# A change to a kernel

A Trainium2 kernel in Tile. Each change is traced through the code before it is run; then its result is given, and at the end why.

## The inputs

From the reference program:

~~~python
kernel_name = 'mk_seq_preln_d2_jaxref_r4_9938b0'
~~~

The reference program's inputs, by name, type and shape:

~~~text
L0_attn_x: float32 [4, 1024, 256]
L0_attn_W_qkv: float32 [256, 768]
L0_attn_W_out: float32 [256, 256]
L0_ffn_gate_w: float32 [256, 8]
L0_ffn_gate_b: float32 [8]
L0_ffn_rw1: float32 [8, 256, 512]
L0_ffn_rb1: float32 [8, 512]
L0_ffn_rw2: float32 [8, 256, 512]
L0_ffn_rb2: float32 [8, 512]
L0_ffn_rw3: float32 [8, 512, 256]
L0_ffn_rb3: float32 [8, 256]
L0_ffn_sw1: float32 [2, 256, 512]
L0_ffn_sb1: float32 [2, 512]
L0_ffn_sw2: float32 [2, 256, 512]
L0_ffn_sb2: float32 [2, 512]
L0_ffn_sw3: float32 [2, 512, 256]
L0_ffn_sb3: float32 [2, 256]
L1_attn_wq: float32 [256, 256]
L1_attn_bq: float32 [256]
L1_attn_wk: float32 [256, 256]
L1_attn_bk: float32 [256]
L1_attn_wv: float32 [256, 256]
L1_attn_bv: float32 [256]
L1_attn_wo: float32 [256, 256]
L1_attn_bo: float32 [256]
L1_attn_gamma: float32 [256]
L1_attn_beta: float32 [256]
L1_ffn_gate_w: float32 [256, 8]
L1_ffn_experts: float32 [8, 256, 256]
~~~

## The kernel

This version passes the check below. Parts that the changes do not touch are left out, as marked.

~~~python
from contextlib import ExitStack
import concourse.bass as bass
import concourse.tile as tile
from concourse import mybir
from concourse._compat import with_exitstack
from concourse.masks import make_identity
F32 = mybir.dt.float32
F32R = mybir.dt.float32r
BF16 = mybir.dt.bfloat16
I32 = mybir.dt.int32
U32 = mybir.dt.uint32
AF = mybir.ActivationFunctionType
ALU = mybir.AluOpType
AX = mybir.AxisListType
PSUM = bass.MemoryType.PSUM
P = 128
D = 256
NB = 4
S = 1024
NT = NB * S // P
UT = 4
UN = UT * P
NU = NT // UT
H = 16
DH = 16
WIN = 64
E = 8
FF = 512
NF = FF // P
CAP = S // E
# ... lines 31 to 67 left out
):
    nc = tc.nc
    mm = nc.tensor.matmul
# ... lines 71 to 80 left out
    def mm_on(*args, **kw):
        return on_tensor(nc.tensor.matmul, *args, **kw)
    def turn_on(*args, **kw):
        return on_tensor(nc.tensor.transpose, *args, **kw)
    const = ctx.enter_context(tc.tile_pool(name="const", bufs=1))
    small = ctx.enter_context(tc.tile_pool(name="small", bufs=3))
    work = ctx.enter_context(tc.tile_pool(name="work", bufs=3))
    banks = ctx.enter_context(ExitStack())
    sets = {}
    def open_banks(**sizes):
        banks.close()
        sets.clear()
        for name, n in sizes.items():
            sets[name] = banks.enter_context(
                tc.tile_pool(name=f"ps_{name}", bufs=n, space=PSUM)
            )
    def open_pairs():
        open_banks(two=3, acc=1, misc=1)
    def two_banks():
        return sets["two"].tile([P, 1024], F32, tag="two", name="two")
# ... lines 101 to 106 left out
        two = two_banks()
# ... lines 108 to 112 left out
    open_banks(one=7, acc=1)
    def one_bank():
        if "one" in sets:
            return lone_bank("one")
        turns.append(0)
        return acc_bank() if len(turns) % 2 else misc_bank()
    turns = []
    x_rows = x_in.rearrange("b s d -> (b s) d")
    out_rows = out.rearrange("b s d -> (b s) d")
    x_t = []
# ... lines 123 to 126 left out
    ident = const.tile([P, P], F32, tag="ident", name="ident")
# ... lines 128 to 137 left out
        base=-DH,
        pattern=[[-32, 4], [0, 32]],
        channel_multiplier=1,
    )
    minus_row = const.tile([P, 1], F32, tag="minus_row", name="minus_row")
    nc.vector.tensor_reduce(minus_row, dsel, AX.X, ALU.max, negate=True)
# ... lines 144 to 150 left out
    first_w.append(first_pool.tile([P, NF, D], F32, name="first2"))
# ... lines 152 to 173 left out
        for kc in range(2):
# ... lines 175 to 180 left out
        for kc in range(2):
# ... lines 182 to 191 left out
        rows = slice(0, 32 * len(tokens))
# ... lines 193 to 195 left out
        rows = slice(0, 32 * n)
# ... lines 197 to 260 left out
    with ExitStack() as lc:
        wpool = lc.enter_context(tc.tile_pool(name="a0_w", bufs=1))
        pool = lc.enter_context(tc.tile_pool(name="a0", bufs=2))
        ST = S // P
        LAG = 2
# ... lines 266 to 270 left out
        with tc.tile_pool(name="a0_raw", bufs=1) as rpool:
# ... lines 272 to 318 left out
        for n, row in enumerate((minus_row, first_row)):
# ... lines 320 to 486 left out
        def weigh(i: int):
# ... lines 488 to 514 left out
            for ab in range(2):
                heads = pt[:, 2 * ab : 2 * ab + 2].rearrange("p r g o c -> p (r g) o c")
                for h in range(2):
                    rows = slice(WIN * h, WIN * h + WIN)
                    for o in range(2):
                        part = heads[rows, :, o]
                        if o == h:
                            nc.gpsimd.affine_select(
                                out=part, in_=part, compare_op=ALU.is_ge, fill=0.0,
                                base=0, pattern=[[0, 8], [1, WIN]], channel_multiplier=-1,
# ... lines 525 to 527 left out
                        else:
                            nc.gpsimd.affine_select(
                                out=part, in_=part, compare_op=ALU.is_ge, fill=0.0,
                                base=-1, pattern=[[0, 8], [-1, WIN]], channel_multiplier=1,
# ... lines 532 to 573 left out
        AHEAD = 3
        EARLY = NT - UT - 4
        job, middle, late = [], [], []
# ... lines 577 to 596 left out
        def end_ffn():
# ... lines 598 to 600 left out
            unit = shared_steps(E, first_w, 0, glu, lambda f: glu[:, f, :])
# ... lines 602 to 623 left out
        for _ in project(0):
# ... lines 625 to 639 left out
        for i in range(NT + LAG + 2):
            last, m = i - LAG, i + AHEAD
# ... lines 642 to 660 left out
            if middle:
                next(middle[0])
                late.append(middle.pop())
            if AHEAD <= m - 1 < NT:
# ... lines 665 to 671 left out
            if 0 <= last < NT:
                sums(last, pts.pop(last), oT_ps)
                oTs[last] = work.tile([P, 512], F32, tag="oT", name="oT0", bufs=2)
                nc.scalar.copy(oTs[last], oT_ps)
        for _ in early_job:
            pass
        in_turn.clear()
        open_pairs()
    def paced(ins, other):
        tc.add_manual_dep(
            ins,
            other.name,
            mybir.DependencyInfo(mybir.DependencyClass.Sync, mybir.DependencyReason.DATA),
            reason="pace",
        )
# ... lines 687 to 696 stand in the diff
    expert_no_i = fpool.tile([P, E], I32, name="expert_no_i")
# ... lines 698 to 720 stand in the diff
    ffn0 = ExitStack()
    with ExitStack() as lc:
        wpool = ffn0.enter_context(tc.tile_pool(name="f0_w", bufs=1))
        spool = ffn0.enter_context(tc.tile_pool(name="f0_s", bufs=1))
        pool = ffn0.enter_context(tc.tile_pool(name="f0", bufs=2))
        f0pool = pool
# ... lines 727 to 743 left out
        for k in range(2):
            t = pool.tile([P, D], F32, tag="yr0", name="sb3_k", bufs=7)
# ... lines 746 to 752 left out
        nc.gpsimd.iota(down_i, pattern=[[-1, E]], base=E, channel_multiplier=0)
# ... lines 754 to 757 left out
        nc.gpsimd.affine_select(
            out=before_m, in_=before_m, compare_op=ALU.is_ge, fill=0.0,
            base=-1, pattern=[[1, P]], channel_multiplier=-1,
# ... lines 761 to 764 left out
        nc.gpsimd.iota(full_i, pattern=[[P, NT]], base=0, channel_multiplier=0)
# ... lines 766 to 780 left out
        def choose():
            def t2(name):
                return small.tile([P, NT, 1], F32, tag=f"{name}_g", name=name)
# ... lines 784 to 814 left out
        def shared(e: int, weights, u: int):
            glu = f0pool.tile([P, NF, UN], F32, tag="glu", name="glu")
            return shared_steps(
                e, weights, u, glu,
                lambda f: f0pool.tile([P, UN], F32, tag="act", name="act", bufs=3),
# ... lines 820 to 841 left out
        for _ in range(2):
            for done in shared(E, first_w, next(first_units)):
                keep(done, 1)
        ps = one_bank()
# ... lines 846 to 869 left out
        tiles = wpool.tile([P, 2, E], F32, name="tiles")
# ... lines 871 to 948 left out
        for job in todo:
# ... lines 950 to 1001 left out
        def up(xbT, ws, nt: int, n: int):
# ... lines 1003 to 1005 left out
            for f0 in range(0, NF, fs):
# ... lines 1007 to 1018 left out
                for ff in range(fs):
                    f = f0 + ff
                    act = pool.tile([P, BT], F32, tag="act", name="act_b", bufs=3)
                    nc.scalar.activation(
# ... lines 1023 to 1025 left out
                        bias=b_blk[0][:, f, n : n + 1],
# ... lines 1027 to 1062 left out
        last = None
        for m, (t0, nt, n) in enumerate(order):
            ws, b3_t, _ = ahead
# ... lines 1066 to 1072 left out
            last = glu, ws[2], b3_t, t0, nt
# ... lines 1074 to 1079 left out
    def wait(n: int):
        for _ in range(n):
            yield 0
    def gate_steps(i0: int, i1: int, bank, lag: int):
        std = small.tile([P, NT], F32, tag="std", name="std")
        nc.scalar.activation(std[:, i0:i1], mv_all[:, i0:i1, 1], AF.Sqrt, bias=eps_t)
        yield from wait(lag)
        nc.vector.reciprocal(rstd_all[:, i0:i1], std[:, i0:i1])
        yield from wait(lag)
# ... lines 1089 to 1101 left out
        yield from wait(2 * lag)
        xTs = []
        for j in range(0, i1 - i0, 2):
            pair = xns[j : j + 2]
            ps = bank()
            for h, xn in enumerate(pair):
                for kc in range(2):
                    c = (2 * h + kc) * P
                    turn_on(ps[:, c : c + P], xn[:, kc * P : (kc + 1) * P], ident)
            xT = gpool.tile([P, 4, P], F32, tag="xTg", name="xTg")
            n = 2 * len(pair)
            nc.scalar.copy(xT[:, :n, :].rearrange("p k t -> p (k t)"), ps[:, : n * P])
            xTs += [xT[:, 2 * h : 2 * h + 2, :] for h in range(len(pair))]
            yield 1
        yield from wait(lag)
        across = gates_across(bank(), gw1, [lambda kc, xT=xT: xT[:, kc, :] for xT in xTs])
        yield 1
        yield from wait(lag)
        nc.vector.tensor_scalar(
            gates[:, i0:i1, :],
            gates_down(bank(), across, i1 - i0),
            CLIP,
            None,
            ALU.max,
# ... lines 1126 to 1213 stand in the diff
        top_v = pool.tile([P, 4, 8], F32, tag="top_v", name="top_v", bufs=1)
        top_i = pool.tile([P, 4, 8], U32, tag="top_i", name="top_i", bufs=1)
        top_f = pool.tile([P, 4, 8], F32, tag="top_f", name="top_f", bufs=1)
        rounds = CAP // 8
        def of_round(k: int):
            return slice(32 * (k // 4), 32 * (k // 4) + 32), k % 4
        last = []
        def behind(do, *args, **kw):
            with ExitStack() as order:
                for ins in last:
                    order.enter_context(tc.issue_after(ins))
                last[:] = [do(*args, **kw).ins]
        for k in range(rounds):
            q, a = of_round(k)
            behind(nc.vector.max, out=top_v[q, a, :], in_=cur[q, a, :])
            yield 0
            if k + 1 < rounds:
                q1, a1 = of_round(k + 1)
                behind(
                    nc.vector.match_replace,
                    out=cur[q1, a1, :], in_to_replace=top_v[q, a, :], in_values=cur[q, a, :],
                    imm_value=-1.0,
                )
                yield 0
            if (k + 1) % (rounds // parts):
                continue
            part = (k + 1) * parts // rounds - 1
            rows = slice(part * P // parts, (part + 1) * P // parts)
            for a in range(4):
                behind(
                    nc.vector.max_index,
                    out=top_i[rows, a, :], in_max=top_v[rows, a, :], in_values=cur[rows, a, :],
                )
# ... lines 1247 to 1253 stand in the diff
                    for h in range(parts):
                        row = 64 * h + 32 * (j % 2) if parts == 2 else 32 * j
# ... lines 1256 to 1271 stand in the diff
            chosen[g, part] = slot_gate, slot_tok, slot_row
            after()
            yield 1
# ... lines 1275 to 1281 stand in the diff
                in_=xn_d[b][:, :],
                in_offset=bass.IndirectOffsetOnAxis(ap=slots[2][:, n : n + 1], axis=0),
            )
            xgs.append(xg)
        newest["rows"] = ga.ins
        return xgs
    def turned(xgs, pool):
        ps = one_bank()
        for h, xg in enumerate(xgs):
            for kc in range(2):
                c = (2 * h + kc) * P
                nc.tensor.transpose(ps[:, c : c + P], xg[:, kc * P : (kc + 1) * P], ident)
# ... lines 1294 to 1301 stand in the diff
                for kc in range(2):
                    mm(
                        ps[:, h * D : (h + 1) * D],
                        lhsT=xgT[:, 2 * h + kc, :],
                        rhs=w_all[:, (2 * m + h) % E, kc, :],
                        start=(kc == 0),
                        stop=(kc == 1),
                    )
            for h in range(2):
                b, e = divmod(2 * m + h, E)
                yg = pool.tile([P, D], F32, tag="yg", name="yg", bufs=4)
                nc.scalar.activation(
# ... lines 1314 to 1327 stand in the diff
            if part:
                order.enter_context(tc.issue_after(newest["ranks"]))
            xgT = turned(xgs, pool)
        ps = two_banks()
        for c in range(2):
            for kc in range(2):
                for h in range(2):
                    half = slice(64 * h, 64 * h + 64)
# ... lines 1336 to 1403 stand in the diff
        apool = lc.enter_context(tc.tile_pool(name="a1_e", bufs=2, side="right"))
        dram = lc.enter_context(tc.tile_pool(name="a1_d", bufs=2, space=bass.MemoryType.DRAM))
        HN = S // H
        HU = UN // HN
        NP = NT
# ... lines 1409 to 1413 left out
        for n, w in enumerate((wq, wk)):
# ... lines 1415 to 1417 left out
            nc.vector.tensor_scalar(
                w_t.rearrange("p k (d c) -> p k d c", c=H),
                w_raw.rearrange("p k (c d) -> p k d c", d=DH),
                1.0 if n else DH**-0.5, None, ALU.mult,
# ... lines 1422 to 1424 left out
        for n, b in enumerate((bq, bk)):
# ... lines 1426 to 1429 left out
        ps = one_bank()
# ... lines 1431 to 1440 left out
        HR = 4 * DH
# ... lines 1442 to 1457 left out
        newest = {}
        def project(u: int):
            xnT = normed[u] = apool.tile([P, 2, UN], F32, tag="xnT", name="xnT_a1", bufs=1)
            for jp in range(UT // 2):
# ... lines 1462 to 1469 left out
                yield from wait(3)
# ... lines 1471 to 1481 left out
            for n, w_t in enumerate(wqk_t):
# ... lines 1483 to 1493 left out
                for g in range(2):
                    bias = b_col[:, 2 * n + g : 2 * n + g + 1]
# ... lines 1496 to 1535 left out
        def load(p: int):
            u, i = divmod(p, UT)
            q_st, k_st = q_ring[p % RING].bitcast(F32), k_ring[p % RING].bitcast(F32)
            for hh in range(2):
# ... lines 1540 to 1542 left out
                for m in range(2):
                    row = HR * hh + 2 * DH * m
# ... lines 1545 to 1549 left out
        def maxima(p: int, j: int, kk: int, tops):
            q_st, k_st = q_ring[p % RING], k_ring[p % RING]
            if "one" in sets and kk:
                whole, sc = [], bank_pair()
            else:
                two = two_banks().rearrange("p (h c) -> p h c", h=2)
                whole, sc = [two], [two[:, 0], two[:, 1]]
            for hh in range(2):
                rows = slice(HR * hh, HR * hh + HR)
# ... lines 1559 to 1565 left out
            if whole:
                last = nc.vector.tensor_reduce(tops[:, :, j, kk], whole[0], AX.X, ALU.max)
            else:
                for hh in range(2):
                    last = nc.vector.tensor_reduce(
# ... lines 1571 to 1595 left out
        def scores(p: int, k: int, rp: int):
            q_st, k_st = q_ring[p % RING], k_ring[p % RING]
            sc = bank_pair()
            cols = slice(rp * 512, (rp + 1) * 512)
            for top in range(2):
                for hh in range(2):
                    rows = slice(HR * hh, HR * hh + HR)
# ... lines 1603 to 1667 left out
        def finish(i0: int, ys):
            n = len(ys)
            lag = 2 if i0 + n < NT else 0
            mv = small.tile([P, 4, 2], F32, tag="mv1", name="mv1")
            for j in range(n):
                st = small.tile([P, 6], F32, tag="st", name="st")
# ... lines 1674 to 1676 left out
            yield from wait(lag)
            std = small.tile([P, 4], F32, tag="std1", name="std1")
            nc.scalar.activation(std[:, :n], mv[:, :n, 1], AF.Sqrt, bias=eps_t)
            yield from wait(lag)
            rstd = small.tile([P, 4], F32, tag="rstd1", name="rstd1")
            nc.vector.reciprocal(rstd[:, :n], std[:, :n])
            yield from wait(lag)
            for j in range(n):
                x = x_t[i0 + j]
                v = nc.gpsimd if lag else nc.vector
                v.tensor_scalar(
                    ys[j], ys[j], mv[:, j, 0:1], rstd[:, j : j + 1], ALU.subtract, ALU.mult
                )
                v.tensor_tensor(ys[j], ys[j], gamma_b, ALU.mult)
                v.tensor_tensor(ys[j], ys[j], beta_b, ALU.add)
                v.tensor_tensor(x, x, ys[j], ALU.add)
                yield from wait(lag)
            yield from wait(2 * lag)
            for j in range(n):
                note(i0 + j)
# ... lines 1697 to 1733 stand in the diff
        def step(jobs) -> int:
            while jobs:
                did = next(jobs[0], None)
                if did is not None:
                    return did
                jobs.pop(0)
            return 0
        def some(idle: bool):
            with ExitStack() as behind:
                for ins in newest.values():
                    behind.enter_context(tc.issue_after(ins))
                step(between)
                step(aside)
                if step(outs) or step(projects) or step(gating) or idle:
                    step(sort)
        def all_of(jobs):
            while jobs:
                step(jobs)
        top_parts, noted = {}, []
        def maxima_step(m: int, kk: int):
            p, j = divmod(m, KT)
            if p >= NP:
                return
            if j == 0 and kk == 0:
                top_parts[p] = small.tile([P, 2, KT, 2], F32, tag="tops", name="tops")
            maxima(p, j, kk, top_parts[p])
            if j == KT - 1 and kk == 1:
                if "one" in sets:
                    noted.append(p)
                else:
                    max_rows(p, top_parts.pop(p))
# ... lines 1765 to 1771 stand in the diff
                in_=ys_d[:, :],
                in_offset=bass.IndirectOffsetOnAxis(ap=slots[k][:, i : i + 1], axis=0),
            )
            if behind is not None:
                paced(ga.ins, behind)
            landing.append((i, k, yr))
        def take(lag: int):
            while len(landing) > lag:
                i, k, yr = landing.pop(0)
                nc.vector.scalar_tensor_tensor(
                    x_t[i], yr, weight[k][:, i, :], x_t[i], ALU.mult, ALU.add
# ... lines 1783 to 1789 left out
        def fetches():
            note_some()
            yield 0
            for i, k in to_fetch:
                fetch(i, k, newest["scalar"])
                yield from wait(2)
                take(2)
                note_some()
            yield from wait(4)
# ... lines 1799 to 1834 left out
        for _ in beside:
            pass
        ffn0.close()
        gpool = fc.enter_context(tc.tile_pool(name="f1", bufs=2))
# ... lines 1839 to 1849 left out
        for _ in values(0):
# ... lines 1851 to 1855 left out
        aside.append(fetches())
        before, oT_ps = None, None
        open_banks(one=5, two=1, acc=1)
        in_turn.append("all")
        for s in range(NP * KT + 1):
            p, k = divmod(s, KT)
            if k == 0:
# ... lines 1863 to 1866 left out
                if p + 3 < NP:
                    load(p + 3)
                if p % UT == 3 and p + 5 < NP:
# ... lines 1870 to 1875 left out
            noted.clear()
            for half in range(2 if p < NP else 0):
                pts.append(scores(p, k, half))
                maxima_step(s + AHEAD, half)
            for half in range(2 if s else 0):
                sums(*divmod(s - 1, KT), half, before, oT_ps)
# ... lines 1882 to 1888 stand in the diff
                nc.scalar.copy(
                    oT.rearrange("p g h n -> p h g n"),
                    oT_ps.rearrange("p (h g n) -> p h g n", h=2, g=4),
                )
                outs.append(put_out(p - 1, oT))
        in_turn.clear()
        open_pairs()
        all_of(outs)
        while between or gating or sort or aside:
            for jobs in (between, gating, sort, aside):
                step(jobs)
    with ExitStack() as lc:
        wpool = lc.enter_context(tc.tile_pool(name="f2_w", bufs=1))
        pool = lc.enter_context(tc.tile_pool(name="f2", bufs=2))
        w_all = wide[:, :4].rearrange("p u k t -> p (u k t)").rearrange(
            "p (e k f) -> p e k f", e=E, k=2
        )
        nc.sync.dma_start(out=w_all, in_=experts.rearrange("e (k p) f -> p e k f", p=P))
        place_i = wide[:, 4].rearrange("p k t -> p (k t)").bitcast(I32)
        paced(
            nc.gpsimd.iota(place_i, pattern=[[1, S]], base=0, channel_multiplier=0).ins, last_xn[0]
# ... lines 1910 to 2017 stand in the diff
    "L0_ffn_rw1", "L0_ffn_rb1", "L0_ffn_rw2", "L0_ffn_rb2", "L0_ffn_rw3", "L0_ffn_rb3",
    "L0_ffn_sw1", "L0_ffn_sb1", "L0_ffn_sw2", "L0_ffn_sb2", "L0_ffn_sw3", "L0_ffn_sb3",
    "L1_attn_wq", "L1_attn_bq", "L1_attn_wk", "L1_attn_bk", "L1_attn_wv", "L1_attn_bv",
    "L1_attn_wo", "L1_attn_bo", "L1_attn_gamma", "L1_attn_beta",
    "L1_ffn_gate_w", "L1_ffn_experts",
]
_OUTS = [((NB, S, D), "float32")]
def kernel(**inputs):
# ... lines 2026 to 2028 left out
    from concourse import mybir as _mybir
    from concourse.bass_utils import run_bass_kernel_spmd as _run
    nc = _bacc.Bacc("TRN2", target_bir_lowering=False, num_devices=1)
    arrays, args = {}, []
    for name in _INS:
        a = _np.ascontiguousarray(inputs[name])
        arrays[f"in_{name}_dram"] = a
        args.append(nc.dram_tensor(f"in_{name}_dram", a.shape, _mybir.dt.from_np(a.dtype), kind="ExternalInput").ap())
    for i, (shape, dtype) in enumerate(_OUTS):
        dt = _mybir.dt.from_np(_np.dtype(dtype))
        args.append(nc.dram_tensor(f"out_{i}_dram", shape, dt, kind="ExternalOutput").ap())
# ... lines 2040 to 2044 left out
~~~

## The check

Each version is built for the chip and then run in the instruction-level simulator with its race detector on. The run must end, and the outputs must be finite and agree with the reference within bounds. A version can fail by a data race, a semaphore race, a deadlock, NaN or inf, wrong values, a read of memory that it has not written, or a refusal by the build. The simulator fills memory that was never written with NaN and refuses most reads of bytes that still belong to an earlier tile. Tile gives a tile its slot at its first write; tiles of one tag take their slots in the order in which the code first writes them, while other ready work may be reordered; a deadlock over slots is found when the kernel is built. The race detector takes semaphore waits and drains, with what follows from them, as order. Queue order serves between TensorE's matmuls and transposes, except in the row-tile case below; on another engine it does not order a compute instruction's write after an earlier compute instruction's read, whatever the distance. It also counts as data races, when nothing orders them, two engines on one PSUM bank and 32-partition quadrant, reads included; two matmuls from different row tiles of one tiling mode into one bank and quadrant; and two Pool instructions in which different Q7 cores both read or both write the same 16 partitions, the cores being counted from each operand's start partition. A wait on an engine's compute instruction covers its earlier compute instructions. Most reads of SBUF or PSUM bytes last written under another tensor's name are refused, padding included.

## Change 1, to the kernel above

~~~diff
--- before.py
+++ after.py
@@ -687,10 +687,8 @@
     fc = ctx.enter_context(ExitStack())
     fpool = fc.enter_context(tc.tile_pool(name="f1_w", bufs=1))
     fdram = fc.enter_context(tc.tile_pool(name="f1_d", bufs=1, space=bass.MemoryType.DRAM))
-    GB = 2
-    GE = GB * E
     TB = S // P
-    GT = GB * TB
+    SEQS = (range(NB - 1), range(NB - 1, NB))
     gw1 = fpool.tile([P, 2, 32], F32, name="gw1")
     nc.vector.memset(gw1, 0.0)
     nc.sync.dma_start(out=gw1[:, :, :E], in_=gate1_w.rearrange("(k p) e -> p k e", p=P))
@@ -698,23 +696,14 @@
     nc.gpsimd.iota(expert_no_i, pattern=[[1, E]], base=0, channel_multiplier=0)
     expert_no = fpool.tile([P, 1, E], F32, name="expert_no")
     nc.vector.tensor_copy(expert_no[:, 0, :], expert_no_i)
-    first_slot = fpool.tile([P, 1, E], F32, name="first_slot")
-    nc.vector.tensor_scalar(first_slot, expert_no, float(CAP), -1.0, ALU.mult, ALU.add)
-    place1_i = fpool.tile([P, 1], I32, name="place1_i")
-    nc.gpsimd.iota(place1_i, pattern=[[0, 1]], base=1, channel_multiplier=1)
-    place1 = fpool.tile([P, 1], F32, name="place1")
-    nc.vector.tensor_copy(place1, place1_i)
     gates = fpool.tile([P, NT, E], F32, name="gates")
     xn_d = [fdram.tile([S, D], F32, name=f"xn_d{b}") for b in range(NB)]
-    y_d = [fdram.tile([E * CAP + 1, D], F32, name=f"y_d{b}") for b in range(NB)]
-    rank_d = [fdram.tile([S * E, 1], F32, name=f"rank_d{b}") for b in range(GB)]
-    none = fpool.tile([P, S * E // P], F32, name="none")
+    y_d = [fdram.tile([(1 + CAP) * E, D], F32, name=f"y_d{b}") for b in range(NB)]
+    none = fpool.tile([4 * E, D // 4], F32, name="none")
     nc.gpsimd.memset(none, 0.0)
-    for b in range(GB):
-        nc.gpsimd.dma_start(out=rank_d[b].rearrange("(p n) o -> p (n o)", p=P), in_=none)
     for b in range(NB):
         nc.gpsimd.dma_start(
-            out=y_d[b][E * CAP :, :].rearrange("o (p n) -> (o p) n", p=4), in_=none[:4, :]
+            out=y_d[b][:E, :].rearrange("o (p n) -> (o p) n", p=4), in_=none
         )
     ones1 = fpool.tile([P, P], F32, name="ones1")
     nc.gpsimd.memset(ones1, 1.0)
@@ -1126,88 +1115,48 @@
         )
         yield 1
     def share_steps(g: int, bank, lag: int):
-        mine = gates[:, g * GT : (g + 1) * GT, :]
-        by_seq = mine.rearrange("p (b t) e -> p b t e", b=GB)
+        n = len(SEQS[g])
+        mine = gates[:, SEQS[g][0] * TB : (SEQS[g][-1] + 1) * TB, :]
+        by_seq = mine.rearrange("p (b t) e -> p b t e", b=n)
         for _ in range(8):
-            part = small.tile([P, GB, E], F32, tag="part", name="part")
+            part = gpool.tile([P, n, E], F32, tag=f"part{g}", name="part")
             nc.vector.tensor_reduce(part, by_seq.rearrange("p b t e -> p b e t"), AX.X, ALU.add)
             for _ in range(lag):
                 yield 0
             ps = bank()
             mm_on(
-                ps[:, :GE], lhsT=ones1, rhs=part.rearrange("p b e -> p (b e)"),
+                ps[:, : n * E], lhsT=ones1, rhs=part.rearrange("p b e -> p (b e)"),
                 start=True, stop=True,
             )
-            rc = small.tile([P, GB, 1, E], F32, tag="rc", name="rc")
-            nc.vector.reciprocal(rc[:, :, 0, :], ps[:, :GE].rearrange("p (b e) -> p b e", b=GB))
-            nc.vector.tensor_tensor(by_seq, by_seq, rc.to_broadcast([P, GB, TB, E]), ALU.mult)
-            rsum = small.tile([P, GT, 1], F32, tag="rsum", name="rsum")
+            rc = gpool.tile([P, n, 1, E], F32, tag=f"rc{g}", name="rc")
+            nc.vector.reciprocal(
+                rc[:, :, 0, :], ps[:, : n * E].rearrange("p (b e) -> p b e", b=n)
+            )
+            nc.vector.tensor_tensor(by_seq, by_seq, rc.to_broadcast([P, n, TB, E]), ALU.mult)
+            rsum = gpool.tile([P, n * TB, 1], F32, tag=f"rsum{g}", name="rsum")
             nc.vector.tensor_reduce(rsum[:, :, 0], mine, AX.X, ALU.add)
             nc.vector.reciprocal(rsum, rsum)
-            nc.vector.tensor_tensor(mine, mine, rsum.to_broadcast([P, GT, E]), ALU.mult)
+            nc.vector.tensor_tensor(
+                mine, mine, rsum.to_broadcast([P, n * TB, E]), ALU.mult
+            )
             yield 1
-    def choose_steps(g: int, bank, chosen, after):
-        by_tile = gpool.tile([P, TB, GE], F32, tag="by_tile", name="by_tile", bufs=1)
-        nc.vector.tensor_copy(
-            by_tile.rearrange("p t (b e) -> p t b e", b=GB),
-            gates[:, g * GT : (g + 1) * GT, :].rearrange("p (b t) e -> p t b e", b=GB),
-        )
-        yield 0
-        cur = gpool.tile([GE, S], F32, tag="cur", name="cur")
-        for hf in range(2):
-            ps = bank()
-            for t in range(TB // 2):
-                turn_on(
-                    ps[:GE, t * P : (t + 1) * P], by_tile[:, hf * TB // 2 + t, :], ident
-                )
-            nc.vector.tensor_copy(cur[:, hf * 512 : (hf + 1) * 512], ps[:GE, :])
-            yield 1
-        top_v = gpool.tile([GE, CAP], F32, tag="top_v", name="top_v", bufs=1)
-        top_i = gpool.tile([GE, CAP], U32, tag="top_i", name="top_i", bufs=1)
-        for k in range(CAP // 8):
-            eight = slice(8 * k, 8 * k + 8)
-            nc.vector.max(out=top_v[:, eight], in_=cur)
-            yield 0
-            nc.vector.max_index(out=top_i[:, eight], in_max=top_v[:, eight], in_values=cur)
-            yield 0
-            if k < CAP // 8 - 1:
-                nxt = gpool.tile([GE, S], F32, tag="cur", name="cur")
-                nc.vector.match_replace(
-                    out=nxt, in_to_replace=top_v[:, eight], in_values=cur, imm_value=-1.0
-                )
-                cur = nxt
-                yield 0
-        top_f = gpool.tile([GE, CAP], F32, tag="top_f", name="top_f", bufs=1)
-        nc.vector.tensor_copy(top_f, top_i)
-        ps = bank()
-        turn_on(ps[:, :GE], top_v, ident[:GE, :GE])
-        turn_on(ps[:, GE : 2 * GE], top_f, ident[:GE, :GE])
-        slot_gate = gpool.tile([P, GE], F32, tag="slot_gate", name="slot_gate", bufs=1)
-        nc.vector.tensor_copy(slot_gate, ps[:, :GE])
-        slot_tok = gpool.tile([P, GE], F32, tag="slot_tok", name="slot_tok", bufs=1)
-        nc.vector.tensor_copy(slot_tok, ps[:, GE : 2 * GE])
-        slot_row = gpool.tile([P, GE], I32, tag="slot_row", name="slot_row", bufs=1)
-        nc.vector.tensor_copy(slot_row, slot_tok)
-        chosen[g] = slot_gate, slot_tok, slot_row
-        after()
-        yield 1
     last_xn = []
-    def choose_halves(g: int, bank, chosen, after, pool, parts: int = 2):
-        by_tile = pool.tile([P, TB, 2, GE], F32, tag="by_tile", name="by_tile", bufs=1)
-        for n in range(2):
+    def choose_parts(g: int, bank, after, parts: int):
+        pool, seqs = gpool, SEQS[g]
+        nr = len(seqs) * E
+        by_tile = pool.tile([P, TB, 32], F32, tag="by_tile", name="by_tile", bufs=1)
+        for n in range(32 // E):
+            b = seqs[n % len(seqs)]
             nc.vector.tensor_copy(
-                by_tile[:, :, n].rearrange("p t (b e) -> p t b e", b=GB),
-                gates[:, g * GT : (g + 1) * GT, :].rearrange("p (b t) e -> p t b e", b=GB),
+                by_tile[:, :, n * E : (n + 1) * E], gates[:, b * TB : (b + 1) * TB, :]
             )
         yield 0
         cur = pool.tile([P, 4, S], F32, tag="cur", name="cur", bufs=1)
         for hf in range(2):
             ps = bank()
             for t in range(TB // 2):
-                nc.tensor.transpose(
-                    ps[:32, t * P : (t + 1) * P],
-                    by_tile[:, hf * TB // 2 + t].rearrange("p n e -> p (n e)"),
-                    ident,
+                turn_on(
+                    ps[:32, t * P : (t + 1) * P], by_tile[:, hf * TB // 2 + t], ident
                 )
             nc.vector.tensor_copy(cur[:32, 0, hf * 512 : (hf + 1) * 512], ps[:32, :])
             yield 1
@@ -1247,7 +1196,7 @@
                 yield 0
             behind(nc.vector.tensor_copy, top_f[rows], top_i[rows])
             ps = bank()
-            n = GE // parts
+            n = nr // parts
             for k0, top in enumerate((top_v, top_f)):
                 for j in range(part * 4 // parts, (part + 1) * 4 // parts):
                     q = slice(32 * j, 32 * j + 32)
@@ -1256,16 +1205,16 @@
                         with ExitStack() as order:
                             if part:
                                 order.enter_context(tc.issue_after(newest["ranks"]))
-                            mm(
+                            mm_on(
                                 ps[row : row + 32, k0 * n : (k0 + 1) * n],
                                 lhsT=top[q].rearrange("p a i -> p (a i)"),
-                                rhs=ident[q, 32 * j + h : 32 * j + GE : parts],
+                                rhs=ident[q, 32 * j + h : 32 * j + nr : parts],
                                 start=True,
                                 stop=True,
                             )
-            slot_gate = pool.tile([P, n], F32, tag=f"slot_gate{part}", name="slot_gate", bufs=1)
-            slot_tok = pool.tile([P, n], F32, tag=f"slot_tok{part}", name="slot_tok", bufs=1)
-            slot_row = pool.tile([P, n], I32, tag=f"slot_row{part}", name="slot_row", bufs=1)
+            slot_gate = pool.tile([P, n], F32, name=f"slot_gate{g}{part}", bufs=1)
+            slot_tok = pool.tile([P, n], F32, name=f"slot_tok{g}{part}", bufs=1)
+            slot_row = pool.tile([P, n], I32, name=f"slot_row{g}{part}", bufs=1)
             nc.vector.tensor_copy(slot_tok, ps[:, n : 2 * n])
             nc.vector.tensor_copy(slot_row, slot_tok)
             nc.scalar.copy(slot_gate, ps[:, :n])
@@ -1275,7 +1224,7 @@
     def take_rows(slots, columns, pool):
         xgs = []
         for b, n in columns:
-            xg = pool.tile([P, D], F32, tag="xg", name="xg", bufs=16)
+            xg = pool.tile([P, D], F32, tag="xg", name="xg", bufs=24)
             ga = nc.gpsimd.indirect_dma_start(
                 out=xg[:, :],
                 out_offset=None,
@@ -1294,8 +1243,10 @@
         xgT = pool.tile([P, 4, P], F32, tag="xgT", name="xgT", bufs=3)
         nc.scalar.copy(xgT.rearrange("p k t -> p (k t)"), ps)
         return xgT
+    def slots_of(b: int, e: int, first: int, n: int):
+        return y_d[b].rearrange("(r e) d -> e r d", e=E)[e, 1 + first : 1 + first + n, :]
     def experts_on(g: int, xgs, pool, w_all):
-        slot_gate = chosen[g][0]
+        slot_gate = chosen[g, 0][0]
         def product(m: int, xgT):
             ps = two_banks()
             for h in range(2):
@@ -1314,14 +1265,15 @@
                     yg, ps[:, h * D : (h + 1) * D], AF.Copy,
                     scale=slot_gate[:, 2 * m + h : 2 * m + h + 1],
                 )
-                nc.sync.dma_start(out=y_d[g * GB + b][e * CAP : (e + 1) * CAP, :], in_=yg)
-        last = None
-        for m in range(GE // 2 + 1):
-            if m < GE // 2:
+                nc.sync.dma_start(out=slots_of(SEQS[g][b], e, 0, CAP), in_=yg)
+        n, last = len(xgs) // 2, None
+        for m in range(n + 1):
+            if m < n:
                 xgT = turned(xgs[2 * m : 2 * m + 2], pool)
             if m:
                 product(m - 1, last)
             last = xgT
+            yield m
     def half_experts(g: int, part: int, m: int, xgs, pool, w_all):
         slot_gate = chosen[g, part][0]
         with ExitStack() as order:
@@ -1336,68 +1288,32 @@
                     mm(
                         ps[half, c * D : (c + 1) * D],
                         lhsT=xgT[:, 2 * c + kc, half],
-                        rhs=w_all[:, (2 * (m + c) + h) % E, kc, :],
+                        rhs=w_all[:, 2 * (m + c) + h, kc, :],
                         start=(kc == 0),
                         stop=(kc == 1),
                     )
         for c in range(2):
-            b = (m + c) // (E // 2)
             yg = pool.tile([P, D], F32, tag="yg", name="yg", bufs=4)
             nc.scalar.activation(
                 yg, ps[:, c * D : (c + 1) * D], AF.Copy, scale=slot_gate[:, m + c : m + c + 1]
             )
             for h in range(2):
-                row = ((2 * (m + c) + h) % E) * CAP + 64 * part
                 newest["outputs"] = nc.sync.dma_start(
-                    out=y_d[g * GB + b][row : row + 64, :], in_=yg[64 * h : 64 * h + 64, :]
+                    out=slots_of(SEQS[g][0], 2 * (m + c) + h, 64 * part, 64),
+                    in_=yg[64 * h : 64 * h + 64, :],
                 ).ins
-    def sources(rank, n: int):
-        def t3(name, e=E):
-            return gpool.tile([P, GT, e], F32, tag=name, name=name, bufs=2)[:, :n]
-        key = t3("key")
-        nc.vector.tensor_scalar(key, rank, float(E), None, ALU.mult)
-        nc.vector.tensor_tensor(key, key, expert_no.to_broadcast([P, n, E]), ALU.add)
-        best = t3("best", 1)
-        nc.vector.tensor_reduce(best[:, :, 0], key, AX.X, ALU.max)
-        nc.vector.tensor_tensor(key, key, best.to_broadcast([P, n, E]), ALU.is_equal)
-        nc.vector.tensor_tensor(rank, rank, first_slot.to_broadcast([P, n, E]), ALU.add)
-        nc.vector.tensor_tensor(key, key, rank, ALU.mult)
-        taken = t3("taken", 1)[:, :, 0]
-        nc.vector.tensor_scalar(taken, best[:, :, 0], E - 0.5, None, ALU.is_gt)
-        src_f = t3("src_f", 1)[:, :, 0]
-        nc.vector.tensor_reduce(src_f, key, AX.X, ALU.add)
-        nc.vector.scalar_tensor_tensor(
-            src_f, src_f, -float(E * CAP), taken, ALU.add, ALU.mult
-        )
-        nc.vector.tensor_scalar(src_f, src_f, float(E * CAP), None, ALU.add)
-        src_row = gpool.tile([P, GT], I32, tag="src_row", name="src_row", bufs=2)[:, :n]
-        newest["numbers"] = nc.vector.tensor_copy(src_row, src_f).ins
-        return src_row
-    taken = []
-    def back(b: int, t: int, src_row, n: int, adder, rows):
+    def back(b: int, t: int, src_row):
         i = b * TB + t
-        yr = rows.tile([P, D], F32, tag=f"yr{b // GB}", name="yr", bufs=16)
         nc.gpsimd.indirect_dma_start(
-            out=yr[:, :],
+            out=x_t[i][:, :],
             out_offset=None,
             in_=y_d[b][:, :],
-            in_offset=bass.IndirectOffsetOnAxis(ap=src_row[:, n : n + 1], axis=0),
-        )
-        adder.tensor_tensor(yr, yr, x_t[i], ALU.add)
-        taken.append((i, yr))
-    def put_taken():
-        with tc.issue_after(newest["outputs"]):
-            for i, yr in taken:
-                nc.sync.dma_start(out=out_rows[i * P : (i + 1) * P, :], in_=yr)
-        taken.clear()
-    def read_ranks():
-        rank = gpool.tile([P, GT, E], F32, tag="rank", name="rank", bufs=1)
-        for b in range(GB):
-            nc.sync.dma_start(
-                out=rank[:, b * TB : (b + 1) * TB, :],
-                in_=rank_d[b].rearrange("(t p e) o -> p t (e o)", p=P, e=E),
-            )
-        return rank
+            in_offset=bass.IndirectOffsetOnAxis(ap=src_row[:, t : t + 1], axis=0),
+            compute_op=ALU.add,
+        )
+    def put(b: int):
+        for i in range(b * TB, (b + 1) * TB):
+            nc.sync.dma_start(out=out_rows[i * P : (i + 1) * P, :], in_=x_t[i])
     chosen = {}
     with ExitStack() as lc:
         wpool = lc.enter_context(tc.tile_pool(name="a1_w", bufs=1, side="right"))
@@ -1697,37 +1613,14 @@
                 yield 0
             yield from wait(lag)
             gating.append(gate_steps(i0, i0 + n, misc_bank, 2 if lag else 0))
-            if i0 + n == GT:
+            if i0 + n == len(SEQS[0]) * TB:
                 gating.append(share_steps(0, misc_bank, 2))
                 gating.append(then(lambda: sort.append(
-                    choose_steps(0, misc_bank, chosen, chose)
+                    choose_parts(0, misc_bank, lambda: None, 1)
                 )))
         def then(f):
             f()
             yield 0
-        def chose():
-            aside.append(ranks())
-        def ranks():
-            slot_tok = chosen[0][1]
-            at = gpool.tile([P, GB, E], F32, tag="at", name="at", bufs=1)
-            nc.vector.scalar_tensor_tensor(
-                at, slot_tok.rearrange("p (b e) -> p b e", b=GB), float(E),
-                expert_no.to_broadcast([P, GB, E]), ALU.mult, ALU.add,
-            )
-            at_i = gpool.tile([P, GE], I32, tag="at_i", name="at_i", bufs=1)
-            nc.vector.tensor_copy(at_i, at.rearrange("p b e -> p (b e)"))
-            yield 0
-            for n in range(GE):
-                sc = nc.gpsimd.indirect_dma_start(
-                    out=rank_d[n // E][:, :],
-                    out_offset=bass.IndirectOffsetOnAxis(ap=at_i[:, n : n + 1], axis=0),
-                    in_=place1[:, :],
-                    in_offset=None,
-                )
-                tc.declare_no_dep(sc.ins, group="to_ranks", reason="places differ")
-                tc.add_to_no_dep_group("to_ranks", sc.ins)
-                paced(sc.ins, newest["scalar"])
-                yield from wait(2)
         AHEAD = 12
         KT = 8
         outs, projects, between, gating, sort, aside = [], [], [], [], [], []
@@ -1765,7 +1658,9 @@
         pools = {"yr": f0pool}
         landing, whole = [], []
         def fetch(i: int, k: int, behind=None):
-            yr = pools["yr"].tile([P, D], F32, tag="yr0", name="yr0", bufs=7)
+            yr = pools["yr"].tile(
+                [P, D], F32, tag="yr0", name="yr0", bufs=7 if pools["yr"] is f0pool else 4
+            )
             ga = nc.gpsimd.indirect_dma_start(
                 out=yr[:, :],
                 out_offset=None,
@@ -1882,7 +1777,7 @@
             for n in due:
                 max_rows(n, top_parts.pop(n))
             for half in range(2):
-                some(half == 0 and k % 4 == 0)
+                some(half == 0 or s + AHEAD >= NP * KT)
             before = pts
             if k == 0 and s:
                 oT = work.tile([P, 4, 2, HN], F32, tag="oT", name="oT1", bufs=2)
@@ -1910,108 +1805,146 @@
         )
         place = wide[:, 5].rearrange("p k t -> p (k t)")
         nc.gpsimd.tensor_copy(place, place_i)
-        slot_col = wpool.tile([P, 2, E // 2, E], BF16, name="slot_col")
-        nc.gpsimd.memset(slot_col, 0.0)
+        whole_col = wpool.tile([P, E, E], BF16, name="whole_col")
+        half_col = wpool.tile([P, 2, E // 2, E], BF16, name="half_col")
+        nc.gpsimd.memset(whole_col, 0.0)
+        nc.gpsimd.memset(half_col, 0.0)
+        slot_i = wpool.tile([P, E], I32, name="slot_i")
+        nc.gpsimd.iota(slot_i, pattern=[[0, E]], base=1, channel_multiplier=1)
+        nc.gpsimd.tensor_scalar(
+            whole_col.rearrange("p n e -> p (n e)")[:, :: E + 1], slot_i, 0.5, None, ALU.mult
+        )
         for h in range(2):
-            slot_i = wpool.tile([P, 2, E // 2], I32, name=f"slot_i{h}")
+            half_i = wpool.tile([P, 2, E // 2], I32, name=f"half_i{h}")
             nc.gpsimd.iota(
-                slot_i, pattern=[[64, 2], [0, E // 2]], base=1 - 64 * h, channel_multiplier=1
+                half_i, pattern=[[64, 2], [0, E // 2]], base=1 - 64 * h, channel_multiplier=1
             )
             half = slice(64 * h, 64 * h + 64)
             for part in range(2):
                 nc.gpsimd.tensor_scalar(
-                    slot_col.rearrange("p n m e -> p n (m e)")[half, part, h :: E + 2],
-                    slot_i[half, part, :], 0.5 + 0.5 * part, None, ALU.mult,
-                )
-        RB = 32 * (GB - 1) + E
-        sums_to = wpool.tile([RB, 1 + S], F32, name="sums_to")
-        nc.gpsimd.memset(sums_to, 0.0)
-        nc.gpsimd.memset(sums_to[:, 0:1], -0.5 * (64 * 65 // 2))
-        def run(job):
-            for _ in job:
-                pass
-        columns = [(n // E, n) for n in range(GE)]
-        xgs0 = take_rows(chosen[0], columns, pool)
-        run(share_steps(1, one_bank, 0))
+                    half_col.rearrange("p n m e -> p n (m e)")[half, part, h :: E + 2],
+                    half_i[half, part, :], 0.5, None, ALU.mult,
+                )
+        times_e = []
+        for n, by in enumerate((E, -E)):
+            unit = wpool.tile([P, P], F32, name=f"times_e{n}")
+            nc.gpsimd.tensor_scalar(unit, ident, float(by), None, ALU.mult)
+            times_e.append(unit)
+        first_sum = -0.5 * (CAP * (CAP + 1) // 2)
+        n0 = len(SEQS[0])
+        sums_to = wpool.tile([32 * (n0 - 1) + E, 1 + S], F32, name="sums_to")
+        nc.gpsimd.memset(sums_to[:, 0:1], first_sum)
+        last_sums = wpool.tile([E, 1 + S], F32, name="last_sums")
+        nc.gpsimd.memset(last_sums[:, 0:1], first_sum)
+        def half_less(g: int, part: int):
+            tok = chosen[g, part][1]
+            less = wpool.tile([P, tok.shape[1]], F32, name=f"half_less{g}{part}")
+            nc.vector.tensor_scalar(less, tok, -1.0, 0.5, ALU.mult, ALU.add)
+            return less
+        def signs(ps, less, n: int, col, start: bool, stop: bool):
+            hot = pool.tile([P, S], BF16, tag="hot", name="hot", bufs=3)
+            nc.scalar.activation(hot, place, AF.Sign, bias=less[:, n : n + 1])
+            for hf in range(2):
+                newest["ranks"] = mm(
+                    ps[:, hf * 512 : (hf + 1) * 512],
+                    lhsT=col,
+                    rhs=hot[:, hf * 512 : (hf + 1) * 512],
+                    start=start,
+                    stop=stop,
+                ).ins
+        def sources(rows, mine):
+            ps = one_bank()
+            one = slice(mine.start, mine.start + 1)
+            for t in range(TB):
+                key = ps[:, t * E : (t + 1) * E]
+                mm(key, lhsT=ones1[one], rhs=expert_no[one, 0], start=True, stop=False)
+                for n, unit in enumerate(times_e):
+                    mm(
+                        key,
+                        lhsT=rows[:, t * P + 1 - n : (t + 1) * P + 1 - n],
+                        rhs=unit[mine, mine],
+                        start=False,
+                        stop=(n == 1),
+                    )
+            src_row = gpool.tile([P, TB], I32, tag="src_row", name="src_row")
+            nc.vector.tensor_reduce(
+                src_row, ps[:, : TB * E].rearrange("p (t e) -> p t e", t=TB), AX.X, ALU.max
+            )
+            return src_row
+        less0 = half_less(0, 0)
+        xgs0 = take_rows(chosen[0, 0], [(n // E, n) for n in range(n0 * E)], pool)
+        rank0 = two_banks()
+        expert_jobs = experts_on(0, xgs0, pool, w_all)
+        def sign_jobs():
+            for n in range(n0 * E):
+                b, e = divmod(n, E)
+                mine = slice(32 * b, 32 * b + E)
+                signs(rank0[mine], less0, n, whole_col[:, e, :], e == 0, e == E - 1)
+                if e == E - 1:
+                    nc.scalar.copy(sums_to[mine, 1:], rank0[mine, :])
+                yield n
+        def rank_jobs(b: int):
+            mine = slice(32 * b, 32 * b + E)
+            return sources(sums_to[mine], mine)
+        def backs(b: int, src_row):
+            for t in range(TB):
+                back(b, t, src_row)
+        sign_job = sign_jobs()
+        for n, _ in enumerate(share_steps(1, one_bank, 0)):
+            if n:
+                next(expert_jobs)
+            if n > 1:
+                next(sign_job)
         ready = []
-        choose = choose_halves(1, one_bank, chosen, lambda: ready.append(0), wpool)
+        choose = choose_parts(1, one_bank, lambda: ready.append(0), 2)
         for _ in range(4):
             next(choose)
-        experts_on(0, xgs0, pool, w_all)
-        for _ in range(8):
+        next_b = 0
+        for n, _ in enumerate(expert_jobs):
             next(choose)
-        src_row = sources(read_ranks(), GT)
-        rest = iter([(b, t) for b in range(GB) for t in range(TB)])
-        def some_back(n: int):
-            with tc.issue_after(newest["rows"]):
-                for _ in range(n):
-                    b, t = next(rest)
-                    back(b, t, src_row, b * TB + t, nc.gpsimd, pool)
-        columns = [(GB + m // (E // 2), m) for m in range(E)]
-        rank_ps = two_banks()
-        def ranks_of(part: int, m: int):
-            tok = chosen[1, part][1][:, m : m + 1]
-            hot = pool.tile([P, S], BF16, tag="hot", name="hot", bufs=3)
-            if part:
-                newest["hot"] = nc.vector.tensor_scalar(hot, place, tok, None, ALU.is_equal).ins
-            else:
-                nc.scalar.activation(hot, place, AF.Sign, bias=half_less[:, m : m + 1])
-            b, mb = divmod(m, E // 2)
-            for hf in range(2):
-                newest["ranks"] = mm(
-                    rank_ps[32 * b : 32 * b + E, hf * 512 : (hf + 1) * 512],
-                    lhsT=slot_col[:, part, mb, :],
-                    rhs=hot[:, hf * 512 : (hf + 1) * 512],
-                    start=(mb == 0),
-                    stop=(mb == E // 2 - 1),
-                ).ins
-        some_back(7)
-        while not ready:
+            for _ in range(3):
+                if next(sign_job, None) == (next_b + 1) * E + 1:
+                    backs(next_b, rank_jobs(next_b))
+                    next_b += 1
+        while next_b == 0 or not ready:
             next(choose)
-        half_less = wpool.tile([P, E], F32, name="half_less")
-        nc.vector.tensor_scalar(half_less, chosen[1, 0][1], -1.0, 0.5, ALU.mult, ALU.add)
+            if next(sign_job, None) == (next_b + 1) * E + 1:
+                backs(next_b, rank_jobs(next_b))
+                next_b += 1
+        put(0)
+        for _ in sign_job:
+            pass
+        columns = [(NB - 1, m) for m in range(E // 2)]
+        rank1 = two_banks()[:E]
+        def last_signs(part: int, m: int, less):
+            signs(
+                rank1, less, m, half_col[:, part, m, :],
+                part == m == 0, part == 1 and m == E // 2 - 1,
+            )
+        less = half_less(1, 0)
         xgs = take_rows(chosen[1, 0], columns, pool)
-        for m in range(0, E, 2):
+        for b in range(next_b, n0):
+            backs(b, rank_jobs(b))
+        for m in range(0, E // 2, 2):
             half_experts(1, 0, m, xgs[m : m + 2], pool, w_all)
             for c in range(2):
-                ranks_of(0, m + c)
+                last_signs(0, m + c, less)
             next(choose)
-        for b in range(GB):
-            nc.scalar.copy(sums_to[32 * b : 32 * b + E, 1:], rank_ps[32 * b : 32 * b + E, :])
-        put_taken()
-        some_back(7)
-        run(choose)
+        for b in range(1, n0):
+            with tc.issue_after(newest["outputs"]):
+                put(b)
+        for _ in choose:
+            pass
+        less = half_less(1, 1)
         xgs = take_rows(chosen[1, 1], columns, pool)
-        some_back(2)
-        src_rows = []
-        for b in range(GB):
-            for m in range(b * E // 2, (b + 1) * E // 2, 2):
-                for c in range(2):
-                    ranks_of(1, m + c)
-                half_experts(1, 1, m, xgs[m : m + 2], pool, w_all)
-            mine = slice(32 * b, 32 * b + E)
-            if b == 0:
-                rank_half = wpool.tile([RB, S], F32, name="rank_half")
-                with tc.issue_after(newest["hot"]):
-                    nc.vector.tensor_tensor(
-                        rank_half, sums_to[:, 1:], sums_to[:, :S], ALU.subtract
-                    )
-            rankT = pool.tile([P, S], F32, tag="rankT", name="rankT")
-            nc.vector.tensor_tensor(rankT[mine], rank_ps[mine, :], rank_half[mine], ALU.add)
-            ps = one_bank()
-            for t in range(TB):
-                nc.tensor.transpose(
-                    ps[:, t * E : (t + 1) * E], rankT[mine, t * P : (t + 1) * P],
-                    ident[mine, mine],
-                )
-            rank = gpool.tile([P, TB, E], F32, tag="rank1", name="rank1")
-            nc.scalar.copy(rank.rearrange("p n e -> p (n e)"), ps[:, : TB * E])
-            src_rows.append(sources(rank, TB))
-        with tc.issue_after(newest["numbers"]):
-            for b in range(GB):
-                for t in range(TB):
-                    back(GB + b, t, src_rows[b], t, nc.vector, pool)
-        put_taken()
+        for m in range(E // 2):
+            last_signs(1, m, less)
+        nc.scalar.copy(last_sums[:, 1:], rank1)
+        for m in range(0, E // 2, 2):
+            half_experts(1, 1, m, xgs[m : m + 2], pool, w_all)
+        src_row = sources(last_sums, slice(0, E))
+        backs(NB - 1, src_row)
+        put(NB - 1)
 _INS = [
     "L0_attn_x", "L0_attn_W_qkv", "L0_attn_W_out",
     "L0_ffn_gate_w", "L0_ffn_gate_b",
~~~

### Trace

1. Hunks in order.
- 687/698: groups become `SEQS = (range(3), range(3,4))`; `rank_d`, `first_slot`, `place1` go; `y_d` is [129·8, 256]; `none` is [32, 64] and zeroes rows `:E`.
- 1126: `share_steps` tiles move to `gpool` with per-group tags; `choose_steps` goes; `choose_parts` serves both groups; `by_tile` is [P, 8, 32].
- 1247/1256: `n = nr // parts`; `mm` becomes `mm_on`; slot tiles are named by g and part.
- 1275: `xg` bufs 24.
- 1294 to 1336: `slots_of`; `experts_on` becomes a generator; `back` becomes an accumulating gather into `x_t[i]`; `put`.
- 1697: `choose_parts(0, misc_bank, ..., 1)` in the attention; `ranks` scatter goes.
- 1765, 1882: `yr0` bufs 4 outside `f0pool`; new `some` condition.
- 1910: `whole_col`, `half_col`, `times_e`, `sums_to` [72, 1025], `last_sums`, new `sources`, `rank0`, `rank1`, new job order.

2. `y_d` layout. The zero DMA has 8·4 = 32 rows of 64, matching `none`. Row = r·8 + e, and `slots_of` writes r = 1..128, the last row being 128·8+7 = 1031 < 1032. All rows are written.

3. Rank arithmetic. `hot[p,s] = Sign(s + 0.5 - tok[p])` is +1 for s ≥ tok. With weight 0.5(p+1), sums[s] − sums[s−1] = p+1 at s = tok. Column 0 holds −0.5·8256, the value when all signs are −1. In `sources`, n=0 reads columns `t*P+1`.. with +8 and n=1 reads `t*P`.. with −8, giving key = e + 8·rank. All terms are multiples of 0.5 under 2^24. An unchosen token yields key 7, a zero row. For the last group, `half_i` gives 64·part + (p − 64h) + 1, both parts at 0.5, total 8256, the same `first_sum`. Weights up to 64 in steps of 0.5 fit bf16. The values agree with the old key `rank*E + expert`.

4. Removed `memset(sums_to, 0.0)`. `sources` reads only `sums_to[mine]`, rows 0-7, 32-39, 64-71: column 0 by the memset, `1:` by `nc.scalar.copy` at e == 7. `rank_jobs(0)` fires at n == 9 and `rank_jobs(1)` at n == 17; n = 25 never comes, so b = 2 runs in the later loop. Each follows its copy.

5. `rank0[mine]` groups start at partitions 0, 32, 64, so each `start=True` clears only its own quadrant. `rank1` has one start and one stop per bank. In `sources`, the start for t+1 clears the bank bits after group t has ended; the data stays.

6. Generator counts. `experts_on` yields 13 times; the share loop takes 7, leaving 6. The signs take 6, then up to 18: 24 in all. Tag `two` has 3 slots: `rank0` holds one and products rotate through two. `rank0` is released by the n = 23 copy before `rank1`. `xg`: 24 tiles in 24 slots, read before the next `take_rows`. No slot cycle shows.

7. `sources` row tiles. `lhsT=ones1[one]` (K=1) and `rows` (K=8) both start at `mine.start`, as do their `rhs`. One call is one row tile, into its own `one_bank()` tile, which closes the question here.

8. Slot matmuls in `choose_parts`, with `parts == 1`, the new call for group 0. The old tail used `parts = 2` only. With parts = 1, `(k + 1) % 16` passes at k = 15, part = 0, one `ps = bank()`, n = 24, and j runs 0..3.
- `lhsT=top[q].rearrange("p a i -> p (a i)")` has K = 32 at partition 32j and M = 32: row tile j.
- `row = ... else 32 * j`: output quadrant j.
- j=0 writes quadrant 0, j=1 quadrant 1, and so on; k0 = 1 repeats with the same j-to-quadrant map. Each quadrant has one row tile, so no bank × quadrant pair is shared.
- For parts = 2, row = 64h + 32(j % 2): part 0 has j=0 on quadrants 0, 2 and j=1 on 1, 3; part 1 takes a fresh `bank()`. Unchanged.
- `rhs=ident[q, 32j : 32j+24]` ends at 120 ≤ 128.
- Slot order: PSUM row 32j + 8a + i is round 4j + a, rank 8(4j+a)+i, matching `whole_col`'s p+1.

9. Readers of that `ps`: `nc.vector.tensor_copy(slot_tok, ...)` and `nc.scalar.copy(slot_gate, ...)` are one tile on two engines, and Tile serializes a same-bank pair within a tensor.

10. `by_tile` for group 0: `seqs[n % 3]` gives 0, 1, 2, 0, so all 32 columns are written. `max_index` for parts = 1 searches `cur[rows, a, :]`, each round's own copy, all 16 written by then. `match_replace` at k = 3 reads `top_v` and `cur` in quadrant 0 and writes quadrant 1; both inputs share a quadrant.

11. `back` with `compute_op=ALU.add`. The Trainium skill, DMA: Bandwidth & Descriptors, puts accumulation on the GpSimd path, which issues it here, and warns that an accumulate beside another access of the same bytes loses writes. The destination is `x_t[i]`, one gather per tile, each element named once; repeated source rows are allowed. The earlier readers of `x_t[i]` and the later `put` are accesses to a pool tile that Tile tracks. `y_d[b][:, :]` is read whole after the strided writes: for b = 0, products m = 0..3 are traced in the share loop; b = 1 needs m ≤ 7, and n = 17 falls in trip 4 (signs 15-17), by which products up to m = 9 are traced. b = 2 and b = 3 follow all theirs. Whether the build accepts an accumulating indirect gather into SBUF, the Trainium skill does not say.

12. Operands. `tensor_reduce(src_row, ...)` reads fp32 PSUM and writes I32 SBUF with exact integers ≤ 1031. GpSimd touches only SBUF (`ident`, `slot_i`, `whole_col`). The diagonal step `:: E + 1` over 64 gives 8 elements, matching `slot_i`. In `half_col`, `half_i[half]` and the output start on the same partition.

13. SBUF space, per partition. Old `gpool`: `cur` [16, S] × 2 = 8 KiB plus small tiles. New `gpool`: `cur` [P, 4, S] = 16 KiB, now allocated during the attention, about 8 KiB more; `yr0` falls from 7 to 4 KiB, `none` frees 192 bytes, and `rank`, `key` and others go. The net is roughly +2 KiB in the attention phase, and the `yr0` cut suggests a tight fit. In the tail: `xg` +8 KiB, `last_sums` +4 KiB, `times_e` +1 KiB, against `yr0`/`yr1` −32 KiB, `rankT` −8 and `rank_half` −4. The attention total depends on left-out pools and cannot be formed.

14. `some(half == 0 or ...)` steps `sort` more often. Group 0's choice starts after tile 24 of 32, and the closing `while between or gating or sort or aside` drains it before `open_pairs`' scope ends. That drain comes after `open_pairs()` has replaced the banks; `bank` is `misc_bank`, called afresh per use, and each `ps` is written and read without a yield between, except none in the transposes or the slot block. `misc_bank`'s definition is left out.

15. `while next_b == 0 or not ready: next(choose)`. `next_b` is 1 by trip 2. `ready` comes at the yield after part 0: 3 setup yields, 16 round yields, 4 index yields, then one more; 10 are spent earlier, so the loop ends without exhausting. Two more `next(choose)` have part 1 left.

16. Weighing. No printed line shows a certain fault. The possible ones are a build refusal for space in the attention phase (step 13) or of the accumulating gather (step 11), then a race on `x_t`. The riskiest new access is the accumulate into `x_t[i]`, closed by `out=x_t[i][:, :]` being a tracked tile with one gather each, traced after its `slots_of` writes. The forecast is a pass.

Verdict before the run: it passes the check (chance of passing: 62 in 100).

### Result

The version passed the check. It also gave the right result on a Trainium2 chip.

## Why change 1 passed

A near version failed with a data race:

~~~text
PsumBankConflict: PSUM bank conflict (core 0): PE WRITE(acc_23902) and the earlier PE WRITE(acc_23902) both use PSUM bank 6, partitions 0-31, and nothing orders them: the earlier instruction is PE instruction #12010 and engine PE is only synchronized with PE instructions through #12003. PSUM collision: two Tensor Engine matmuls from different row tiles (stationary operands at SBUF partitions 32 and 0, tiling mode 32x128) write the same PSUM bank quadrant (partitions 0-127 and 0-127) without ordering. The PE array runs different row tiles of one tiling mode concurrently; on trn2 this is NRT error 1004 (PSUM_COLLISION) at 4 or more fp32 columns per matmul and silently wrong sums at 1-2 columns [cut]
~~~

From that version to this one:

~~~diff
--- before.py
+++ after.py
@@ -1855,7 +1855,8 @@
         def sources(rows, mine):
             ps = one_bank()
+            one = slice(mine.start, mine.start + 1)
             for t in range(TB):
                 key = ps[:, t * E : (t + 1) * E]
-                mm(key, lhsT=ones1[:1], rhs=expert_no[:1, 0], start=True, stop=False)
+                mm(key, lhsT=ones1[one], rhs=expert_no[one, 0], start=True, stop=False)
                 for n, unit in enumerate(times_e):
                     mm(
~~~

The most fragile place is the new `sources`. Each `key` group is three matmuls into the same columns of one `one_bank()` tile: a K=1 seed with `expert_no`, then two K=8 products whose `lhsT=rows[...]` starts at `mine.start` (0, 32 or 64 for `sums_to[mine]`). The output spans all 128 partitions, so all four quadrants of the bank are written.

The rule, as the check and the message give it: queue order orders TensorE instructions except across row tiles, and two row tiles of one tiling mode may not write one bank and quadrant unordered. The Trainium skill, PSUM — Partial Sum Buffer, agrees.

The line `one = slice(mine.start, mine.start + 1)` keeps it right. It puts `ones1[one]` and `expert_no[one, 0]` on the same start partition as `rows`, so the whole group is one row tile.

The near version used `ones1[:1]` and `expert_no[:1, 0]`, pinned to partition 0. Its message names stationary operands at partitions 32 and 0, mode 32x128, both writing partitions 0-127. That is likely the call with `mine` starting at 32, where the seed meets a `rows` product. With `mine` at 0 the two coincide. The message reports status 1004 from 4 columns up, and these matmuls write 8. The near version on a chip: not run.

The trace in hindsight. The forecast was right. Step 7 decided it, closing the row-tile question with `ones1[one]`, though step 16 ranked the accumulate riskier.

Step 6's counts hold: `experts_on` gives 7 + 6 = 13 yields, and the signs run 6 + 18 = 24. Step 13: "`none` frees 192 bytes" is false; it is 64 fp32 per partition both before and after, so it frees nothing.

Steps 13 and 14 rested on left-out pools and `misc_bank`; step 11 rested on builder behaviour. The pass settles the space and the accumulating gather, and the chip run gave right values.

To carry over. When a new matmul joins an accumulation group in one PSUM bank and the group's operands start at a varying partition (0, 32, 64), check the start partition of every `lhsT` and `rhs` for each call, small seed operands included. Different row tiles of one tiling mode on one bank and quadrant are not ordered by the queue.
